# A change to a kernel

A Trainium2 kernel in raw Bass. Each change is traced through the code before it is run; then its result is given, and at the end why.

## The inputs

From the reference program:

~~~python
kernel_name = 'mk_xattn_ffn_d2_seqx_r4_3f2755'
~~~

The reference program's inputs, by name, type and shape:

~~~text
x: float32 [16, 128, 512]
ctx_2048: float32 [16, 128, 512]
L0_xattn_w_in: float32 [384, 128]
L0_xattn_b_in: float32 [384]
L0_xattn_w_out: float32 [128, 128]
L0_xattn_b_out: float32 [128]
L0_xattn_w_ct: float32 [128, 128]
L0_xattn_b_ct: float32 [128]
L0_ffn_weight1: bfloat16 [1408, 512]
L0_ffn_weight2: bfloat16 [1408, 512]
L0_ffn_weight3: bfloat16 [512, 1408]
L1_xattn_wq: float32 [512, 512]
L1_xattn_bq: float32 [512]
L1_xattn_wkv: float32 [1024, 512]
L1_xattn_bkv: float32 [1024]
L1_xattn_wp: float32 [512, 512]
L1_xattn_bp: float32 [512]
L1_ffn_gate_w: float32 [32, 512]
L1_ffn_bias: float32 [32]
L1_ffn_w_gate: float32 [32, 256, 512]
L1_ffn_w_up: float32 [32, 256, 512]
L1_ffn_w_down: float32 [32, 512, 256]
L1_ffn_sg: float32 [256, 512]
L1_ffn_su: float32 [256, 512]
L1_ffn_sd: float32 [512, 256]
~~~

## The kernel

This version passes the check below. Parts that the changes do not touch are left out, as marked.

~~~python
import math
from contextlib import ExitStack
import concourse.bass as bass
from concourse import mybir
ALU = mybir.AluOpType
ACT = mybir.ActivationFunctionType
AX = mybir.AxisListType
F32 = mybir.dt.float32
F16 = mybir.dt.float16
BF16 = mybir.dt.bfloat16
U32 = mybir.dt.uint32
P = 128
# ... lines 13 to 18 left out
QT = D // P
# ... lines 20 to 22 left out
KT = D // P
BLK = 64
WCOL = 3 * FF * D // P
# ... lines 26 to 49 left out
def phase_layer0_attention(nc, T, I):
    ctx = ExitStack()
    sb = lambda n, s, d: ctx.enter_context(nc.sbuf_tensor(n, s, d))
# ... lines 53 to 57 left out
    x, wn = T["x"], T["wn"]
# ... lines 59 to 65 left out
    bias = sb("bias0", [P, 5], F32)
# ... lines 67 to 84 left out
    ot = sb("o_t", [P, D], F32)
# ... lines 86 to 144 left out
    def ge(e, s, v):
        if not isinstance(v, int) or v > 0:
            e.wait_ge(s, v)
# ... lines 148 to 157 left out
    def chunk_cols(qt):
        lo, hi = max(0, qt * P - BAND), min(D, qt * P + P + BAND)
        return lo, hi, lo - (qt * P - BAND)
# ... lines 161 to 167 left out
    columns = lambda m: blocked(wn[:, bass.ds(m * CH, CH)])
# ... lines 169 to 171 left out
    MNB = MBLK // P
# ... lines 173 to 176 left out
    with nc.Block() as block:
        @block.sync
        def _(sp):
            load_x(sp, 0)
            sp.dma_start(w_in[:], I["w_in_t"].rearrange("e (c o) -> e c o", c=3)).then_inc(s_w, 16)
            sp.dma_start(bias[:, 0:3], I["b_in"]).then_inc(s_w, 16)
            sp.dma_start(bv_row[:], row(I["b_in_row"][2 * P:3 * P])).then_inc(s_w, 16)
            load_x(sp, 1)
            sp.dma_start(bias[:, 3:4], I["b_out"]).then_inc(s_wo, 16)
            sp.dma_start(bias[:, 4:5], I["b_ct"]).then_inc(s_wo, 16)
# ... lines 187 to 230 left out
        def _(pool):
# ... lines 232 to 243 left out
            def load_nf(m):
                src = I[("nf_w1", "nf_w2", "nf_w3")[m]]
                n = src.shape[1]
                pool.dma_start(wn[:, m * MCOL:(m + 1) * MCOL].rearrange("p (t n) -> p t n", n=n),
# ... lines 248 to 284 left out
        def _(act):
# ... lines 286 to 288 left out
            def root(lo, hi):
                act.wait_ge(s_mv, hi)
                act.activation(std[:, lo:hi], mv[:, lo:hi, 1:2], ACT.Sqrt, bias=T["eps"][:, 0:1]).then_inc(s_std, 1)
            root(0, 2)
            def first_part(i, b, k):
# ... lines 294 to 297 left out
                act.activation(parts[:, k, 0, :], G[k][:], ACT.Identity, bias=bias[:, k:k + 1]).then_inc(s_p1, 1)
# ... lines 299 to 301 left out
            def norm_x(i, b):
                ge(act, s_proj, 2 * i - 2)
                ge(act, s_vp, i - 1)
                act.activation(xn[:, b, :], x[:, i, :], ACT.Identity, bias=nmr[:, i, :], scale=rstd[:, i, :]).then_inc(s_xn, 1)
            def nf4_sign(m, g, k):
# ... lines 307 to 309 left out
                act.activation(above[:, g, k, :], lvl[:, g, :], ACT.Sign, bias=cut[:, k - NDV:k - NDV + 1]).then_inc(s_sg, 1)
            def exps(u, c):
# ... lines 312 to 314 left out
                act.activation(pt[:, c, :], SP[c % 2][:].rearrange("p a w -> p (a w)")[:, a:z], ACT.Exp, scale=D0 ** -0.5).then_inc(s_e, 1)
# ... lines 316 to 323 left out
            def relu(i):
                act.wait_ge(s_op, i + 1)
                ge(act, s_y, i)
                act.activation(ro[:], G[0][:], ACT.Relu, bias=bias[:, 3:4]).then_inc(s_ro, 1)
            def magnitudes(k):
# ... lines 329 to 332 left out
                act.activation(buf, blocked(wn[:, m * MCOL:(m + 1) * MCOL])[:, lo:hi, :], ACT.Abs).then_inc(s_abs, 1)
# ... lines 334 to 338 left out
            def square_sum(b):
                n = b - DVE_ROWS
                ge(act, s_rs2, n - 1)
                act.activation(unread[:, n % 2, :], x[:, b, :], ACT.Square, bias=negmean[:, b, :], accum_out=sqsum[:, b, :]).then_inc(s_rs2, 1)
# ... lines 343 to 361 left out
            act.activation(std[:, DVE_ROWS:NB], sqsum[:, DVE_ROWS:NB], ACT.Sqrt, scale=1.0 / D, bias=T["eps"][:, 0:1]).then_inc(s_std, 1)
# ... lines 363 to 402 left out
        def _(pe):
# ... lines 404 to 414 left out
            def smax(u, b, g, c):
                hp, qt = c // QT, c % QT
                lo, hi, off = chunk_cols(qt)
                m = M[c % 2]
                ge(pe, s_mx, 8 * u + c - 1)
                for k in range(2):
                    h = 4 * g + 2 * hp + k
                    mm = pe.matmul(m[:, k, off:off + hi - lo], qst[0:96, b, h, qt * P:qt * P + P],
# ... lines 423 to 427 left out
            def scores(u, b, g, c):
                kp, j = c // 4, c % 4
                h = 4 * g + j
                ge(pe, s_e, 8 * u + c - 1)
                s = SP[c % 2]
                a, z = kept(kp)
                pe.matmul(s[:].rearrange("p a w -> p (a w)")[:, a:z], identb[:],
                          mask[:].rearrange("p a w -> p (a w)")[:, a:z], start=True, stop=False)
                for k in range(2):
                    kt = 2 * kp + k
                    lo, hi, off = chunk_cols(kt)
                    mm = pe.matmul(s[:, k, off:off + hi - lo], kst[0:98, b, h, kt * P:(kt + 1) * P],
                                   qst[0:98, b, h, lo:hi], start=False, stop=(k == 1))
                mm.then_inc(s_s, 1)
            def pv(u, b, g, kp):
# ... lines 443 to 445 left out
                for k in range(2):
                    kt = 2 * kp + k
                    lo, hi, off = chunk_cols(kt)
                    for j in range(4):
                        mm = pe.matmul(O[32 * j:32 * j + 32, lo:hi], va[:, b, kt, 4 * g + j, :],
                                       pt[:, 4 * kp + j, k * WIN + off - kept(kp)[0]:k * WIN + off - kept(kp)[0] + hi - lo],
                                       start=(kt == 0), stop=(kt == QT - 1), skip_group_check=True)
# ... lines 453 to 470 left out
            def nf4_sum(m, g, ks):
# ... lines 472 to 476 left out
                for k in ks:
                    mm = pe.matmul(NF[:], ident16[:] if k < NDV else half16[:, k - NDV, :], above[:, g, k, :], start=(k == 0), stop=(k == NLV - 1), skip_group_check=True)
# ... lines 479 to 507 left out
            def body(j, i, b, first, last, final):
                for c in range(8):
# ... lines 510 to 519 left out
                    scores(2 * i, b, 0, c)
# ... lines 521 to 552 left out
                for c in range(8):
# ... lines 554 to 560 left out
                    scores(2 * i + 1, b, 1, c)
# ... lines 562 to 614 left out
        def _(dve):
# ... lines 616 to 636 left out
            def resid_part(i, k):
                dve.wait_ge(s_p1, 2 * i + k + 1)
                ge(dve, s_p3, 2 * i + k - 1)
                dve.scalar_tensor_tensor(out=resid[:, k, :], in0=G[k][:], scalar=bias[:, k:k + 1],
# ... lines 641 to 655 left out
            def take_max(u, g, c):
                hp, qt = c // QT, c % QT
                lo, hi, off = chunk_cols(qt)
                dve.wait_ge(s_smax, 8 * u + c + 1)
                if c == 0:
                    ge(dve, s_mT, u - 1)
                ge(dve, s_mx, 8 * u + c - 1)
                dve.nop(nofuse=True)
                for k in range(2):
                    at = 8 * hp + QT * k + qt
                    op = dve.tensor_tensor_reduce(masked[:, c % 2, k, off:off + hi - lo], M[c % 2][:, k, off:off + hi - lo], mask[:, k, off:off + hi - lo],
                                                  1.0, -3e38, ALU.add, ALU.max, mx[:, g, at:at + 1])
                op.then_inc(s_mx, 1)
# ... lines 669 to 692 left out
            def add_x(i):
                dve.wait_ge(s_ct, i + 1)
                dve.scalar_tensor_tensor(out=x[:, i, :], in0=G[1][:], scalar=bias[:, 4:5], in1=x[:, i, :],
# ... lines 696 to 709 left out
            def block_max(j):
# ... lines 711 to 715 left out
                dve.tensor_reduce(sc1[:, m * MNB + lo:m * MNB + hi], buf[:, :, 0:BLK // 8], AX.X, ALU.max).then_inc(s_am, 1)
# ... lines 717 to 721 left out
            def block_recip(lo, hi):
                at = slice(lo * MNB, hi * MNB)
                dve.wait_ge(s_am, 1 if lo == 0 else 5)
                chain(dve.tensor_scalar(rsc1[:, at], sc1[:, at], TINY, None, ALU.max))
                chain(dve.reciprocal(rsc1[:, at], rsc1[:, at]))
            def block_sums(lo, hi):
                dve.wait_ge(s_scr, 16 if lo == 0 else 32)
                dve.tensor_reduce(sums[0:SBP, lo:hi], sca[:, lo:hi].rearrange("p m s k -> p m (s k)"), AX.X, ALU.add).then_inc(s_sum, 1)
# ... lines 730 to 732 left out
            def block_scales(lo, hi):
# ... lines 734 to 738 left out
                chain(dve.tensor_reduce(t, a, AX.X, ALU.max, apply_absolute_value=True))
# ... lines 740 to 749 left out
            dve.tensor_reduce(sc1[:, 0:MNB], blocked(wn[:, 0:MCOL]), AX.X, ALU.max, apply_absolute_value=True).then_inc(s_am, 1)
# ... lines 751 to 754 left out
            for c in range(8):
                take_max(0, 0, c)
            max_parts(0, 0)
            for c in range(8):
                take_max(1, 1, c)
# ... lines 760 to 785 left out
            def body(j, i, b, first, last, final):
                second = isinstance(i, int) and i == 1
                for c in range(8):
                    if not final:
                        take_max(2 * i + 2, 0, c)
# ... lines 791 to 813 left out
                for c in range(8):
                    if not final:
                        take_max(2 * i + 3, 1, c)
# ... lines 817 to 852 left out
            dve.tensor_reduce(T["wmax"][:], rep[:, 0:2 * MBLK // P].rearrange("p (m k) -> p m k", m=2), AX.X, ALU.max,
# ... lines 854 to 859 left out
def attention_weights(nc, ctx, nat):
    sb = lambda n, s, d: ctx.enter_context(nc.sbuf_tensor(n, s, d))
    sem = lambda n: ctx.enter_context(nc.semaphore(n))
    return {
        "bank": ctx.enter_context(nc.psum_tensor("c_r0", [P, D], F32)),
# ... lines 865 to 871 left out
        "bqk": sb("c_bqk", [P, 2 * KT], F32),
        "bv": sb("c_bv", [P, D], F32),
        "bp": sb("c_bp", [P, D], F32),
        "wq_t": sb("c_wq_t", [P, KT, D], BF16),
        "mv": sb("c_mv", [P, NB, 2], F32),
        "std": sb("c_std", [P, NB, 1], F32),
        "rstd": sb("c_rstd", [P, NB, 1], F32),
        "s_w": sem("c_w"), "s_wr": sem("c_wrow_in"), "s_wch": sem("c_w_int"), "s_wi": sem("c_w_step"),
        "s_wT": sem("c_w_turn"), "s_wc": sem("c_w_copy"), "s_ctx": [sem("c_ctx0"), sem("c_ctx1")], "s_k": sem("c_k_mm"),
        "s_z": sem("c_zero"), "s_mv": sem("c_mv_done"), "s_std": sem("c_std_done"), "s_rstd": sem("c_rstd_done"),
    }
def load_attention_weights(sp, W, I):
    for m, name in enumerate(("wq", "wp")):
        sp.dma_start(W["nat"][:, m, :, :], I[name].rearrange("(o p) n -> p o n", p=P)).then_inc(W["s_w"], 16)
    sp.dma_start(W["kv"][:], I["wkv_t"].rearrange("(k p) n -> p k n", p=P)).then_inc(W["s_wr"], 16)
    sp.dma_start(W["bqk"][:, 0:KT], I["bq"]).then_inc(W["s_wr"], 16)
    sp.dma_start(W["bqk"][:, KT:2 * KT], I["bk"]).then_inc(W["s_wr"], 16)
    sp.dma_start(W["bv"][:], row(I["bv"])).then_inc(W["s_wr"], 16)
    sp.dma_start(W["bp"][:], row(I["bp"])).then_inc(W["s_wr"], 16)
CG = 2 * P
EARLY = NB - 4
def context_tiles(T):
# ... lines 894 to 900 stand in the diff
WEIGHT_PARTS = 9
def round_attention_weights(dve, W, ident, part):
    nat, s_wi = W["nat"], W["s_wi"]
    if part < 2:
        dve.wait_ge(W["s_w"], 32)
        dve.tensor_reduce(W["absmax"][:, part], nat[:, part], AX.X, ALU.max, apply_absolute_value=True).then_inc(s_wi, 1)
    elif part == 2:
        dve.wait_ge(s_wi, 2)
        dve.tensor_scalar(W["scale"][:], W["absmax"][:], 1.0 / 127.0, 1e-8, ALU.mult, ALU.max).then_inc(s_wi, 1)
        dve.wait_ge(s_wi, 3)
        dve.reciprocal(W["recip"][:], W["scale"][:]).then_inc(s_wi, 1)
    elif part < 5:
        m = part - 3
        dve.wait_ge(s_wi, 4)
        for t in range(KT):
            op = dve.tensor_scalar(nat[:, m, t, :], nat[:, m, t, :], W["recip"][:, m, t:t + 1], RND, ALU.mult, ALU.add)
        op.then_inc(s_wi, 1)
    elif part < 7:
        m = part - 5
        dve.wait_ge(s_wi, 5 + m)
        dve.tensor_scalar(W["int"][:, m], nat[:, m], -RND, None, ALU.add).then_inc(W["s_wch"], 1)
    elif part == 7:
# ... lines 923 to 927 left out
def phase_layer0_ffn(nc, T, I, W):
    ctx = ExitStack()
    sb = lambda n, s, d: ctx.enter_context(nc.sbuf_tensor(n, s, d))
# ... lines 931 to 934 left out
    x, wn, ident, identb, ones = T["x"], T["wn"], T["ident"], T["identb"], T["ones"]
# ... lines 936 to 968 left out
    def ge(e, s, val):
        if not isinstance(val, int) or val > 0:
            e.wait_ge(s, val)
# ... lines 972 to 1006 left out
    with nc.Block() as block:
# ... lines 1008 to 1013 left out
        def _(pool):
# ... lines 1015 to 1019 left out
            pool.memset(first_key_tiles(T), 0.0).then_inc(W["s_z"], 1)
        @block.tensor
        def _(pe):
# ... lines 1023 to 1030 left out
            for p, (what, n, _, _) in enumerate(order):
# ... lines 1032 to 1038 left out
                for t, (col, m, f) in enumerate(banks[n]):
                    mm = pe.transpose(bank16(PS[place(p)], BF16)[:, t * P:(t + 1) * P], wn[:, col:col + P], identb[:])
# ... lines 1041 to 1103 left out
        def _(act):
            copy = lambda d, s: act.activation(d, s, ACT.Copy)
            def root(gi):
                act.wait_ge(s_mv, GT * gi + GT)
                ge(act, s_rstd, 2 * gi)
                act.activation(std[:], mv[:, :, 1:2], ACT.Sqrt, bias=T["eps"][:, 0:1]).then_inc(s_std, 1)
            turned = 0
            for p, (what, n, _, _) in enumerate(order):
# ... lines 1112 to 1118 left out
                elif what == "x" and n % 2 == 0:
# ... lines 1120 to 1128 left out
            def body(g, last):
                for ft in range(FT):
# ... lines 1131 to 1133 left out
                    if ft == 4 and last:
                        act.wait_ge(W["s_mv"], 1)
                        act.activation(W["std"][:, 0:EARLY], W["mv"][:, 0:EARLY, 1:2], ACT.Sqrt, bias=T["eps"][:, 0:1]).then_inc(W["s_std"], 1)
# ... lines 1137 to 1145 left out
        def _(dve):
# ... lines 1147 to 1150 left out
            def rows(gi, t):
                return x[:, bass.ds(GT * gi + t, 1), :].rearrange("p o d -> p (o d)")
            def row_stats(gi, t):
                ge(dve, s_n, GT * gi)
                dve.bn_stats(stats[:, t, :], rows(gi, t)).then_inc(s_st, 1)
# ... lines 1156 to 1164 left out
            def split_rows(gi, t):
# ... lines 1166 to 1169 left out
                dve.tensor_scalar(xn[:, t % 2, :], rows(gi, t), mv[:, t, 0:1], rstd[:, t, :], ALU.subtract, ALU.mult).then_inc(s_n, 1)
# ... lines 1171 to 1177 left out
            dve.tensor_reduce(wm[:], PS[7][0:2, 0:P], AX.X, ALU.max).then_inc(s_wm, 1)
# ... lines 1179 to 1195 left out
            for p, (what, n, _, _) in enumerate(order):
# ... lines 1197 to 1201 left out
                elif what == "x" and n % 2 == 1:
# ... lines 1203 to 1212 left out
            def body(g, last):
                for ft in range(FT):
# ... lines 1215 to 1226 left out
                    else:
                        if ft < GT:
                            row_stats(g + 1, ft)
                        elif ft == GT + 1:
                            invert(g + 1)
                        elif ft > GT + 1 and ft < 2 * GT + 2:
# ... lines 1233 to 1238 left out
                for t in range(GT):
                    dve.scalar_tensor_tensor(out=rows(g, t), in0=O[t][:], scalar=hinv[:, 0:1], in1=rows(g, t),
                                             op0=ALU.mult, op1=ALU.add).then_inc(s_x2, 1)
                for t in range(0 if last else GT):
                    dve.wait_ge(s_x2, GT * g + GT + t + 1)
                    dve.bn_stats(T["stats"][:, bass.ds(GT * g + t, 1), :].rearrange("p o s -> p (o s)"), rows(g, t)).then_inc(s_st3, 1)
            groups(dve, body)
    ctx.close()
def phase_layer1_attention(nc, T, I, W):
    ctx = ExitStack()
    sb = lambda n, s, d: ctx.enter_context(nc.sbuf_tensor(n, s, d))
    sem = lambda n: ctx.enter_context(nc.semaphore(n))
    x, ident, identb, ones = T["x"], T["ident"], T["identb"], T["ones"]
    H, DH, SCALE = H1, D1, D1 ** -0.5
    GB = 2
    GN = GB * P
    NG = NB // GB
    w_int, w_s, diag, wkv, bqk, bv_row, bp_row = (W[k] for k in ("int", "scale", "diag", "kv", "bqk", "bv", "bp"))
    s_w, s_wr, s_wch = W["s_w"], W["s_wr"], W["s_wch"]
    wq_t, mv, std, rstd = (W[k] for k in ("wq_t", "mv", "std", "rstd"))
    wp_t = sb("c_wp_t", [P, KT, D], BF16)
    wp_row = sb("c_wp_row", [P, D], F32)
    ct = context_tiles(T)
    xn = sb("c_xn", [P, D], F32)
    am = sb("c_am", [P, 2], F32)
    rr = sb("c_rr", [P, 1], F32)
    xq = sb("c_xq", [P, 2, D], BF16)
    sxd = sb("c_sx_diag", [P, 2, P], F32)
    xqt = sb("c_xq_t", [P, KT, GN], BF16)
# ... lines 1268 to 1274 stand in the diff
    pr = sb("c_probs", [P, 2, 4, P], F32)
    sm = sb("c_sums", [P, 2, H], F32)
    pt = sb("c_probs_t", [P, 2, 4 * P], F32)
    oc = sb("c_o_t", [P, D], F32)
    rs = sb("c_o_recip", [P, H], F32)
    on = sb("c_o", [P, D], F32)
    oam = sb("c_o_am", [P, 2, 1], F32)
    orr = sb("c_o_rr", [P, 1], F32)
    oq = sb("c_oq", [P, D], BF16)
    oqt = sb("c_oq_t", [P, KT, P], BF16)
    od = sb("c_out", [P, D], F32)
    HL = NB - 4
    mvh = sb("c_next_mv", [P, HL, 2], F32)
    stdh = sb("c_next_std", [P, HL, 1], F32)
    rstdh = sb("c_next_rstd", [P, HL, 1], F32)
    ht = T["ht"]
    free_w = w_int[:].rearrange("p m t c -> p (m t c)").bitcast(F32)
    def next_rows(lo, hi):
        return free_k[:, lo * D:hi * D] if hi <= 8 else free_w[:, (lo - 8) * D:(hi - 8) * D]
    SB = [b[:].rearrange("p (j m) -> p j m", m=P) for b in T["gate_banks"]]
    TB = [ctx.enter_context(nc.psum_tensor(f"c_t{k}", [P, 4 * P], F32)) for k in range(2)]
    OB = ctx.enter_context(nc.psum_tensor("c_ob", [P, D], F32))
# ... lines 1297 to 1301 left out
    s_q, s_qs, s_qb, s_kc, s_v, s_vc = (sem(n) for n in
        ("c_q_mm", "c_q_scale", "c_q_bias", "c_k_copy", "c_v_mm", "c_v_copy"))
    s_S, s_nm, s_ex, s_T, s_pc, s_pv = (sem(n) for n in ("c_scores", "c_max", "c_exp", "c_p_turn", "c_p_copy", "c_pv"))
# ... lines 1305 to 1309 left out
    def ge(e, s, val):
        if not isinstance(val, int) or val > 0:
            e.wait_ge(s, val)
# ... lines 1313 to 1322 left out
    def k_at(ot):
        return (R[1], slice(0, GN)) if ot == 3 else (R[0], slice((ot % 2) * GN, (ot % 2 + 1) * GN))
# ... lines 1325 to 1327 left out
    with nc.Block() as block:
# ... lines 1329 to 1348 left out
        def _(pool):
            pool.wait_ge(s_xq, 2)
            pool.memset(kbd[1], 0.0).then_inc(s_z, 1)
# ... lines 1352 to 1363 left out
            pool.wait_ge(s_S, 4 * (NB - 2))
# ... lines 1365 to 1367 left out
        def _(pe):
# ... lines 1369 to 1374 left out
            def k_proj(g, par, ot):
                bank, at = k_at(ot)
# ... lines 1377 to 1379 left out
                elif ot == 2:
                    pe.wait_ge(s_vc, 2 * g + 2)
                elif ot == 3:
                    pe.wait_ge(s_xqc, 2 * g + 2)
                    pe.wait_ge(s_sxc, g + 1)
                for kt in range(KT):
                    mm = pe.matmul(bank[:, at], wkv[:, kt, ot * P:(ot + 1) * P], ct[:, par, kt, :],
                                   start=(kt == 0), stop=(kt == KT - 1))
                mm.then_inc(s_k, 1)
            def v_proj(g, par, bb, half):
# ... lines 1390 to 1394 left out
                for kt in (2 * half, 2 * half + 1):
                    mm = pe.matmul(R[1 - bb][:], ct[:, par, kt, bb * P:(bb + 1) * P], wkv[:, kt, D:2 * D],
                                   start=(kt == 0), stop=(kt == KT - 1), skip_group_check=True)
# ... lines 1398 to 1408 left out
            def sx_rows():
                for bb in range(GB):
# ... lines 1411 to 1419 left out
                    for kt in range(KT):
                        mm = pe.matmul(R[half][:, o * GN:(o + 1) * GN], wq_t[:, kt, ot * P:(ot + 1) * P], xqt[:, kt, :],
                                       start=(kt == 0), stop=(kt == KT - 1))
                mm.then_inc(s_q, 1)
            def piece(g, par, k):
                if k == 0:
                    k_proj(g, par, 0)
                    k_proj(g, par, 1)
                elif k == 1:
                    v_proj(g, par, 0, 0)
                elif k == 2:
                    v_proj(g, par, 0, 1)
                    v_proj(g, par, 1, 0)
                elif k == 3:
                    v_proj(g, par, 1, 1)
                    xq_turn(g, 0)
                elif k == 4:
                    xq_turn(g, 1)
                    sx_rows()
                    k_proj(g, par, 2)
                    k_proj(g, par, 3)
                elif k == 6:
# ... lines 1442 to 1451 stand in the diff
                for j in range(4):
                    mm = pe.transpose(TB[k % 2][:, j * P:(j + 1) * P], pr[:, k % 2, j, :], ident[:])
                mm.then_inc(s_T, 1)
            def pv(par, bb, ot):
                for j in range(4):
                    mm = pe.matmul(OB[32 * j:32 * j + 32, ot * P:(ot + 1) * P], v[:, par, bb, (4 * ot + j) * DH:(4 * ot + j + 1) * DH],
                                   pt[:, ot % 2, j * P:(j + 1) * P], start=True, stop=True, skip_group_check=True)
                mm.then_inc(s_pv, 1)
            def o_turn(i):
                pe.wait_ge(s_oc, i + 1)
                ge(pe, s_os, i)
                for t in range(KT):
                    mm = pe.transpose(R[2][:, t * P:(t + 1) * P], oc[:, t * P:(t + 1) * P], ident[:])
                mm.then_inc(s_on, 1)
            def oq_turn(i):
                pe.wait_ge(s_oq, i + 1)
                for t in range(KT):
                    mm = pe.transpose(bank16(R[2])[:, t * P:(t + 1) * P], oq[:, t * P:(t + 1) * P], identb[:])
                mm.then_inc(s_oqT, 1)
            def out(i):
                pe.wait_ge(s_oqc, i + 1)
                for t in range(KT):
                    mm = pe.matmul(R[2][:], oqt[:, t, :], wp_t[:, t, :], start=(t == 0), stop=(t == KT - 1))
                mm.then_inc(s_out, 1)
            def gate_part(it, ts):
                for t in ts:
                    pe.matmul(T["gate_banks"][it][:], T["shared"][2][1][:, t, it * P:(it + 1) * P], ht[:, t, 0:4 * P],
                              start=(t == 0), stop=False, skip_group_check=True)
# ... lines 1480 to 1485 left out
                for t in range(KT):
                    mm = pe.transpose(R[m % 2][:, t * P:(t + 1) * P], next_rows(m, m + 1)[:, t * P:(t + 1) * P], ident[:])
                mm.then_inc(s_ht, 1)
            v_proj(0, 0, 0, 0)
            v_proj(0, 0, 0, 1)
            for n in range(KT, 2 * KT):
                weight_turn(n)
            pe.wait_ge(s_wch, 3)
            for t in range(KT):
                mm = pe.matmul(R[2][:, t * P:(t + 1) * P], ones[:], diag[:, t, :], start=True, stop=True)
            mm.then_inc(s_wrow, 1)
            v_proj(0, 0, 1, 0)
            for k in range(3, 8):
                piece(0, 0, k)
            pe.wait_ge(s_wc, 2 * KT + 1)
            def body(g, par, first, last):
                for bb in range(GB):
                    i = 2 * g + bb
                    par1, bb1 = (par, 0) if bb == 1 else (1 - par, 1)
                    start = first and bb == 0
                    if bb == 0:
                        pe.wait_ge(s_kc, 4 * g + 4)
# ... lines 1508 to 1516 stand in the diff
                            turn(n - 1, 3)
                        if ot >= 2:
                            if ot == 2:
                                ge(pe, s_oc, i)
                            pe.wait_ge(s_pc, n - 1)
                            pv(par, bb, ot - 2)
                        elif not start:
                            pe.wait_ge(s_pc, n - 1)
                            pv(par1, bb1, ot + 2)
                        if not last:
                            piece(g + 1, 1 - par, 4 * bb + ot)
                        if ot == 0 and not start and not (first and bb == 1):
                            oq_turn(i - 2)
                        if ot == 1 and not start and not (first and bb == 1):
                            out(i - 2)
                        if ot == 2 and not start:
                            o_turn(i - 1)
                        if last and 4 * bb + ot >= 2:
                            for m in range(2):
                                next_turn(2 * (4 * bb + ot - 2) + m)
            pairs(pe, body)
            n = 4 * NB
# ... lines 1539 to 1545 left out
            o_turn(NB - 1)
            pe.wait_ge(s_sw, 64)
            pe.wait_ge(s_hc, 4)
            pe.wait_ge(s_ex, 4 * NB)
            gate_part(0, range(0, KT - 1))
            gate_part(1, range(0, 1))
            oq_turn(NB - 1)
            out(NB - 1)
            gate_part(1, range(1, KT - 1))
        @block.scalar
        def _(act):
            act.wait_ge(s_wr, 16 * 5)
            act.mul(bqk[:, 0:KT], bqk[:, 0:KT], SCALE).then_inc(s_std, 1)
            def weight_copy(n):
                m, t = n // KT, n % KT
                act.wait_ge(s_wT, n + 1)
                act.activation((wq_t, wp_t)[m][:, :, t * P:(t + 1) * P],
                               w_bank(n)[:, 0:D].rearrange("p (k c) -> p k c", c=P), ACT.Copy).then_inc(s_wc, 1)
            act.wait_ge(s_z, 1)
            act.wait_ge(s_std, 2)
            def k_copy(g, par, ot):
                bank, at = k_at(ot)
# ... lines 1568 to 1574 stand in the diff
            def xq_copy(g, bb):
                if bb == 0:
                    act.wait_ge(s_xqT, 2 * g + 1)
                else:
                    act.wait_ge(s_sx, g + 1)
                ge(act, s_q, 2 * g)
                act.activation(xqt[:, :, bb * P:(bb + 1) * P], bank16(R[1])[:, 0:D].rearrange("p (k c) -> p k c", c=P),
                               ACT.Copy).then_inc(s_xqc, 1)
            def sx_copy(g):
                ge(act, s_qs, 2 * g)
                act.activation(sx_row[:], R[1][:, GN:2 * GN], ACT.Copy).then_inc(s_sxc, 1)
            def q_bias(g, par, half):
                act.wait_ge(s_qs, 2 * g + half + 1)
                for o in range(2):
# ... lines 1589 to 1600 stand in the diff
                    sx_copy(g)
# ... lines 1602 to 1607 stand in the diff
            def o_copy(i):
                act.wait_ge(s_pv, 4 * i + 4)
                ge(act, s_on, i)
                act.activation(oc[:], OB[:], ACT.Copy).then_inc(s_oc, 1)
            def oq_copy(i):
                act.wait_ge(s_oqT, i + 1)
# ... lines 1614 to 1620 stand in the diff
                    act.wait_ge(s_wrow, 1)
                    act.activation(wp_row[:], R[2][:], ACT.Copy).then_inc(s_wc, 1)
            q_bias(0, 0, 0)
            act.wait_ge(s_z, 2)
            def next_copy(m):
                act.wait_ge(s_ht, m + 1)
                act.activation(ht[:, :, m * P:(m + 1) * P], R[m % 2][:].rearrange("p (k c) -> p k c", c=P), ACT.Copy).then_inc(s_hc, 1)
            def body(g, par, first, last):
                for bb in range(GB):
                    i = 2 * g + bb
                    start = first and bb == 0
                    for ot in range(KT):
                        n = 4 * i + ot
                        if ot == 1 and not start and not (first and bb == 1):
# ... lines 1635 to 1654 stand in the diff
                        if last and 4 * bb + ot >= 2:
                            for m in range(2):
                                next_copy(2 * (4 * bb + ot - 2) + m)
            pairs(act, body)
            oq_copy(NB - 2)
            o_copy(NB - 1)
            oq_copy(NB - 1)
        @block.vector
        def _(dve):
            QS = 5
            def row_scale(g, bb):
                i = 2 * g + bb
                c0 = QS * i
                ge(dve, s_sx, g)
                ge(dve, s_xq, i)
                dve.tensor_scalar(xn[:], x[:, i, :], mv[:, i, 0:1], rstd[:, i, :], ALU.subtract, ALU.mult).then_inc(s_ch, 1)
                dve.wait_ge(s_ch, c0 + 1)
                dve.tensor_reduce(am[:, 0:1], xn[:], AX.X, ALU.max, apply_absolute_value=True).then_inc(s_ch, 1)
                dve.wait_ge(s_ch, c0 + 2)
                dve.tensor_scalar(am[:, 1:2], am[:, 0:1], 1.0 / 127.0, 1e-8, ALU.mult, ALU.max).then_inc(s_ch, 1)
                dve.wait_ge(s_ch, c0 + 3)
                dve.reciprocal(rr[:], am[:, 1:2]).then_inc(s_ch, 1)
# ... lines 1677 to 1687 left out
            def q_scale(g, half):
                dve.wait_ge(s_q, 2 * g + half + 1)
                dve.wait_ge(s_sxc, g + 1)
                ge(dve, s_qb, 2 * g + half)
                for o in range(2):
                    ot = 2 * half + o
                    op = dve.scalar_tensor_tensor(out=qs[:, o, :], in0=R[half][:, o * GN:(o + 1) * GN],
                                                  scalar=w_s[:, 0, ot:ot + 1], in1=sx_row[:], op0=ALU.mult, op1=ALU.mult)
                op.then_inc(s_qs, 1)
            def early_piece(g, par, k):
                if k == 3:
                    v_copy(g, par, 0)
                elif k == 4:
                    v_copy(g, par, 1)
            def late_piece(g, k):
                if k == 0:
                    row_scale(g, 0)
                elif k == 1:
                    row_round(g, 0)
                    row_scale(g, 1)
                elif k == 2:
                    row_round(g, 1)
# ... lines 1710 to 1718 stand in the diff
                dve.tensor_copy(pt[:, k % 2, :], TB[k % 2][:]).then_inc(s_pc, 1)
            OS = 4
            def o_norm(i, bb):
                c0 = OS * i
                dve.wait_ge(s_on, i + 1)
                ge(dve, s_om, i)
                dve.reciprocal(rs[:], sm[:, bb, :]).then_inc(s_rs, 1)
                dve.wait_ge(s_rs, i + 1)
                ge(dve, s_oq, i)
                dve.tensor_tensor(on[:].rearrange("p (h d) -> p h d", d=DH), R[2][:].rearrange("p (h d) -> p h d", d=DH),
                                  rs[:].rearrange("p (h o) -> p h o", o=1).broadcast_to((P, H, DH)), ALU.mult).then_inc(s_om, 1)
                dve.wait_ge(s_om, i + 1)
                dve.tensor_reduce(orr[:], on[:], AX.X, ALU.max, apply_absolute_value=True).then_inc(s_och, 1)
            def o_round(i, bb):
                c0 = OS * i
                dve.wait_ge(s_och, c0 + 1)
                ge(dve, s_os, i - 1)
                dve.tensor_scalar(oam[:, bb, :], orr[:], 1.0 / 127.0, 1e-8, ALU.mult, ALU.max).then_inc(s_och, 1)
                dve.wait_ge(s_och, c0 + 2)
                dve.reciprocal(orr[:], oam[:, bb, :]).then_inc(s_och, 1)
                dve.wait_ge(s_och, c0 + 3)
                dve.tensor_scalar(on[:], on[:], orr[:, 0:1], RND, ALU.mult, ALU.add).then_inc(s_och, 1)
# ... lines 1741 to 1756 left out
            row_scale(0, 0)
            row_round(0, 0)
            v_copy(0, 0, 0)
            row_scale(0, 1)
            row_round(0, 1)
            for b in range(EARLY, NB):
                dve.bn_stats(T["stats"][:, b, :], x[:, b, :]).then_inc(s_st4, 1)
            dve.wait_ge(s_st4, NB - EARLY)
            for b in range(EARLY, NB):
                op = dve.bn_aggr(mv[:, b, :], T["stats"][:, b, :])
            op.then_inc(s_mv, 1)
            v_copy(0, 0, 1)
            q_scale(0, 0)
            dve.wait_ge(s_std, 3)
            dve.reciprocal(rstd[:, EARLY:NB], std[:, EARLY:NB]).then_inc(s_rstd, 1)
            dve.wait_ge(s_rstd, 2)
            dve.wait_ge(s_wc, 2 * KT + 1)
            def body(g, par, first, last):
                for bb in range(GB):
                    i = 2 * g + bb
                    start = first and bb == 0
                    for ot in range(KT):
# ... lines 1779 to 1785 stand in the diff
                            early_piece(g + 1, 1 - par, 4 * bb + ot)
                        if ot == 0 and not start and not (first and bb == 1):
                            o_round(i - 2, bb)
                        if ot >= 1:
                            p_copy(n - 1, ot - 1)
                        elif not start:
                            p_copy(n - 1, 3)
                        if ot == 2 and not start and not (first and bb == 1):
                            add_x(i - 2)
                        if isinstance(g, int) and g == NG - 2 and bb == 1 and ot == 2:
                            dve.wait_ge(s_st, HL)
                            for b in range(HL):
                                op = dve.bn_aggr(mvh[:, b, :], T["stats"][:, b, :])
                            op.then_inc(s_hm, 1)
                        if not last:
                            late_piece(g + 1, 4 * bb + ot)
                        if ot == 3 and not start:
                            o_norm(i - 1, 1 - bb)
                        if last and bb == 0 and ot == 0:
                            dve.wait_ge(s_hsd, 1)
                            dve.reciprocal(rstdh[:], stdh[:]).then_inc(s_hr, 1)
            pairs(dve, body)
# ... lines 1808 to 1816 left out
def phase_layer1_moe(nc, T, I, out):
    ctx = ExitStack()
    sb = lambda n, s, d: ctx.enter_context(nc.sbuf_tensor(n, s, d))
    sem = lambda n: ctx.enter_context(nc.semaphore(n))
# ... lines 1821 to 1844 left out
    def ge(e, s, val):
        if not isinstance(val, int) or val > 0:
            e.wait_ge(s, val)
# ... lines 1848 to 1851 left out
    gwt, bias, sgu, sd = (dst for _, dst in T["shared"])
# ... lines 1853 to 1892 left out
    GB = T["gate_banks"]
# ... lines 1894 to 1900 left out
    XB = [b[:].rearrange("p (t c) -> p t c", t=2) for b in GB]
    LAST = YB + GB
    H2 = D // 2
    rows_of = [slice(0, S0), slice(0, S1)]
# ... lines 1905 to 1926 left out
    with nc.Block() as block:
        @block.gpsimd
        def _(pool):
# ... lines 1930 to 1949 left out
            def gather(e, buf, q):
                here = isinstance(e, int) and e < 4
                pool.wait_ge(s_lst, 5 * q + (3 if here else 5))
                if here:
                    at, at_pair = gidx[:, e:e + 1], gpair[:, e // 2:e // 2 + 1]
                else:
                    at, at_pair = gst[:, buf, 0:1], gsp[:, buf // 2, 0:1]
# ... lines 1957 to 1964 left out
                pool.indirect_dma_start(xg[:, buf, :], None, h_dram,
                                        bass.IndirectOffsetOnAxis(ap=at, axis=0)).then_inc(s_gt[buf], 16)
# ... lines 1967 to 1988 left out
            def body(q, first, build, last):
                if build:
                    quad_vals(q + 2)
                for k in range(4):
# ... lines 1993 to 1995 left out
                    elif not last:
# ... lines 1997 to 2032 left out
        def _(pe):
            def lists_half(q, half):
# ... lines 2035 to 2038 left out
                for tl in range(HT):
                    for jj in range(4):
                        mm = pe.matmul(LB[32 * jj:32 * jj + NV, 0:CAP], vq[:, half * HT + tl, jj, :], oh[:, half, tl, jj, :],
                                       start=(half == 0 and tl == 0), stop=(half == 1 and tl == HT - 1), skip_group_check=True)
                mm.then_inc(s_lm, 1)
            def lists_turn(q):
# ... lines 2045 to 2047 left out
                for k in range(2):
                    mm = pe.matmul(LTB[S1 * k:S1 * k + S1, 1, :], lsb[:, S0:CAP], ident[:], start=True, stop=True, skip_group_check=True)
                mm.then_inc(s_ltn, 1)
            def shared_gate(j, part=[(it, t) for it in range(IT) for t in range(KT)], skip=False):
                ge(pe, s_si, 2 * j)
                for it, t in part:
                    mm = pe.matmul(GB[it][:], sgu[:, t, it * P:(it + 1) * P], ht[:, t, j * GT:(j + 1) * GT],
                                   start=(t == 0), stop=(t == KT - 1), skip_group_check=skip)
# ... lines 2056 to 2063 left out
            def logits():
                pe.wait_ge(s_tc, 4)
                for t in range(KT):
                    for j in range(NG):
                        mm = pe.matmul(LB[NE * j:NE * j + NE, :], gwt[:, t, :], ht[:, t, j * GT:(j + 1) * GT],
                                       start=(t == 0), stop=(t == KT - 1), skip_group_check=True)
# ... lines 2070 to 2090 left out
            def count_earlier():
                pe.wait_ge(s_k, 7)
                pe.wait_ge(s_ch, MASKED)
                pe.matmul(LB[:], tri[:], maskb[:].rearrange("p b e -> p (b e)"), start=True, stop=False, skip_group_check=True)
                for b in range(NB - 1):
                    mm = pe.matmul(LB[:, (b + 1) * NE:], oneb[:], maskb[:, b:b + 1, :].broadcast_to((P, NB - 1 - b, NE)),
                                   start=False, stop=(b == NB - 2), skip_group_check=True)
# ... lines 2098 to 2130 left out
            def down(e, par):
                pe.wait_ge(s_wd[par], 8 * (e - par) + 16)
                pe.wait_ge(s_it, e + 1)
                for a in range(2):
# ... lines 2135 to 2138 left out
                    for it in range(IT):
                        if a == 0:
                            mm = pe.matmul(YB[0][:], it_[:, par, it, 0:S0], wd[:, par, it, :], start=(it == 0), stop=(it == IT - 1))
                        else:
                            for k in range(2):
                                mm = pe.matmul(YB[1][S1 * k:S1 * k + S1, 0:H2], it_[:, par, it, S0:CAP], wd[:, par, it, k * H2:(k + 1) * H2],
                                               start=(it == 0), stop=(it == IT - 1), skip_group_check=True)
# ... lines 2146 to 2166 left out
            def body(q, first, build, last):
                for k in range(4):
# ... lines 2169 to 2172 left out
                    elif not last:
# ... lines 2174 to 2190 left out
        def _(act):
            act.wait_ge(s_mv, 1)
            act.activation(std[:], mv[:, :, 1:2], ACT.Sqrt, bias=T["eps"][:, 0:1]).then_inc(s_std, 1)
# ... lines 2194 to 2199 left out
            act.activation(tmp[1][:], tmp[0][:], ACT.Exp, scale=-1.0).then_inc(s_act, 1)
            act.wait_ge(s_ch, 2)
            act.activation(tmp[2][:], tmp[0][:], ACT.Ln).then_inc(s_act, 1)
            def shared_silu(j):
                for it in range(IT):
                    act.wait_ge(s_g, 2 * j + it + 1)
                    ge(act, s_y, 4 * j - 4)
                    act.activation(si[:, j % 2, it, :], GB[it][:], ACT.Silu).then_inc(s_si, 1)
# ... lines 2208 to 2228 left out
            def weigh(e, par):
                for a in range(2):
# ... lines 2231 to 2236 left out
                    else:
                        for k in range(2):
                            part = slice(S1 * k, S1 * k + S1)
# ... lines 2240 to 2263 left out
        def _(dve):
# ... lines 2265 to 2294 left out
            def list_done(q):
# ... lines 2296 to 2307 left out
                for k in range(2):
                    lanes = slice(S1 * k, S1 * k + S1)
# ... lines 2310 to 2344 left out
            chain(dve.tensor_tensor(em[:], sc[:], bias[:].rearrange("p (o e) -> p o e", o=1).broadcast_to((P, NB, NE)), ALU.add))
# ... lines 2346 to 2359 left out
            chain(dve.tensor_reduce(den[:], sc[:], AX.X, ALU.add))
# ... lines 2361 to 2402 left out
            def body(q, first, build, last):
                for k in range(4):
# ... lines 2405 to 2416 left out
                    elif build and k == 2:
# ... lines 2418 to 2423 left out
def build(nc, I, out):
    with ExitStack() as ctx:
        sb = lambda n, s, d: ctx.enter_context(nc.sbuf_tensor(n, s, d))
        T = {
            "ctx": ctx,
            "x": sb("x_sb", [P, NB, D], F32),
            "ident": sb("ident", [P, P], F32),
            "identb": sb("identb", [P, P], BF16),
            "ones": sb("ones", [P, P], F32),
# ... lines 2433 to 2438 left out
        with nc.sbuf_tensor("nf4_w", [P, WCOL], BF16) as wn, ExitStack() as kept, ExitStack() as ahead:
            T["wn"] = wn
            phase_layer0_attention(nc, T, I)
            nat = kept.enter_context(nc.sbuf_tensor("c_wnat", [P, 2, KT, D], F32))
            T["gate_banks"] = [kept.enter_context(nc.psum_tensor(f"d_sg{k}", [P, D], F32)) for k in range(2)]
            W = attention_weights(nc, ahead, nat)
            phase_layer0_ffn(nc, T, I, W)
            T["ht"] = wn[:].bitcast(F32)[:, 0:KT * NB * P].rearrange("p (k t) -> p k t", k=KT)
# ... lines 2447 to 2455 left out
def host_layout(inp):
# ... lines 2457 to 2461 left out
    rows = np.concatenate([turn, P + turn, 2 * P + np.arange(P)])
    tiles = lambda w: c(w.transpose(0, 2, 1).reshape(w.shape[0], -1, P, w.shape[1]).transpose(0, 2, 1, 3))
    return {
        "x": c(a["x"]),
        "ctx": c(a["ctx_2048"]),
        "w_in_t": c(wi[rows].T),
        "b_in": c(bi[rows].reshape(3, P).T),
# ... lines 2469 to 2501 left out
~~~

## The check

Each version is built for the chip and then run in the instruction-level simulator with its race detector on. The run must end, and the outputs must be finite and agree with the reference within bounds. A version can fail by a data race, a semaphore race, a deadlock, NaN or inf, wrong values, a read of memory that it has not written, or a refusal by the build. The simulator fills memory that was never written with NaN and refuses most reads of bytes that still belong to an earlier tile.

## Change 1, to the kernel above

~~~diff
--- before.py
+++ after.py
@@ -894,7 +894,7 @@
     n = KT * 2 * 4 * P
     return T["wn"][:].bitcast(F32)[:, n:n + 2 * KT * CG].rearrange("p (a k t) -> p a k t", a=2, k=KT)
 def first_key_tiles(T):
-    return T["wn"][:].bitcast(F32)[:, 0:KT * 2 * 4 * P].rearrange("p (o b j c) -> p o b j c", o=KT, b=2, j=4)
+    return T["wn"][:].bitcast(F32)[:, 0:KT * 2 * 2 * P].rearrange("p (o b s c) -> p o b s c", o=KT, b=2, s=2)
 def load_context(sp, T, I, W, g, par):
     src = I["ctx_t"].rearrange("(k p) t -> p k t", p=P)
     sp.dma_start(context_tiles(T)[:, par, :, :], src[:, :, bass.ds(g * CG, CG)]).then_inc(W["s_ctx"][par], 16)
@@ -1268,7 +1268,7 @@
     sx_row = sb("c_sx_row", [P, GN], F32)
     qs = sb("c_q_scaled", [P, 2, GN], F32)
     qt = sb("c_q_t", [P, 2, KT, GN], F32)
-    kbd = [first_key_tiles(T), sb("c_k_diag", [P, KT, GB, 4, P], F32)[:]]
+    kbd = [first_key_tiles(T), sb("c_k_diag", [P, KT, GB, 2, P], F32)[:]]
     free_k = sb("c_next_rows", [P, 8 * D], F32)
     v = sb("c_v", [P, 2, GB, D], F32)
     nm = sb("c_negmax", [P, 2, 4], F32)
@@ -1442,10 +1442,15 @@
                     q_proj(g, 0)
                 elif k == 7:
                     q_proj(g, 1)
-            def scores(n, par, bb, ot):
-                ge(pe, s_ex, n - 1)
-                pe.matmul(SB[ot % 2][:], qt[:, par, ot, bb * P:(bb + 1) * P], kbd[par][:, ot, bb, :, :],
-                          start=True, stop=True).then_inc(s_S, 1)
+            def score_pair(n, par, bb, ot):
+                ge(pe, s_ex, n)
+                for o in range(2):
+                    for a in range(2):
+                        rows = slice(64 * a, 64 * a + 64)
+                        mm = pe.matmul(SB[a][:, 2 * o:2 * o + 2, :], qt[rows, par, ot + o, bb * P:(bb + 1) * P],
+                                       kbd[par][rows, ot + o, bb, :, :], start=True, stop=True, skip_group_check=True)
+                        if o == 1:
+                            mm.then_inc(s_S, 1)
             def turn(n, k):
                 pe.wait_ge(s_ex, n + 1)
                 ge(pe, s_pc, n - 1)
@@ -1508,9 +1513,10 @@
                         pe.wait_ge(s_vc, 2 * g + 2)
                     for ot in range(KT):
                         n = 4 * i + ot
-                        if bb == 0 and ot % 2 == 0:
-                            pe.wait_ge(s_qb, 2 * g + ot // 2 + 1)
-                        scores(n, par, bb, ot)
+                        if ot % 2 == 0:
+                            if bb == 0:
+                                pe.wait_ge(s_qb, 2 * g + ot // 2 + 1)
+                            score_pair(n, par, bb, ot)
                         if ot >= 1:
                             turn(n - 1, ot - 1)
                         elif not start:
@@ -1568,7 +1574,7 @@
                 act.wait_ge(s_k, 4 * g + max(ot + 1, 2))
                 for j in range(4):
                     rows = slice(32 * j, 32 * j + 32)
-                    op = act.activation(kbd[par][rows, ot, :, j, :],
+                    op = act.activation(kbd[par][rows, ot, :, j % 2, :],
                                         bank[rows, at].rearrange("p (b m) -> p b m", b=GB),
                                         ACT.Identity, bias=bqk[rows, KT + ot:KT + ot + 1])
                 op.then_inc(s_kc, 1)
@@ -1589,12 +1595,8 @@
                     ot = 2 * half + o
                     op = act.activation(qt[:, par, ot, :], qs[:, o, :], ACT.Identity, bias=bqk[:, ot:ot + 1])
                 op.then_inc(s_qb, 1)
-            def piece(g, par, k):
-                if k == 0:
-                    k_copy(g, par, 0)
-                elif k == 1:
-                    k_copy(g, par, 1)
-                elif k == 3:
+            def rows_piece(g, k):
+                if k == 3:
                     xq_copy(g, 0)
                 elif k == 4:
                     xq_copy(g, 1)
@@ -1602,6 +1604,12 @@
                     if isinstance(g, int) and g == 0:
                         act.wait_ge(s_mv, 2)
                         act.activation(std[:, EARLY:NB], mv[:, EARLY:NB, 1:2], ACT.Sqrt, bias=T["eps"][:, 0:1]).then_inc(s_std, 1)
+            def key_piece(g, par, k):
+                if k == 0:
+                    k_copy(g, par, 0)
+                elif k == 1:
+                    k_copy(g, par, 1)
+                elif k == 4:
                     k_copy(g, par, 2)
                 elif k == 5:
                     k_copy(g, par, 3)
@@ -1614,7 +1622,8 @@
                 ge(act, s_out, i)
                 act.activation(oqt[:], bank16(R[2])[:, 0:D].rearrange("p (k c) -> p k c", c=P), ACT.Copy).then_inc(s_oqc, 1)
             for k in range(8):
-                piece(0, 0, k)
+                rows_piece(0, k)
+                key_piece(0, 0, k)
                 if k == 1:
                     for n in range(KT, 2 * KT):
                         weight_copy(n)
@@ -1635,20 +1644,27 @@
                             oq_copy(i - 2)
                         if ot == 3 and bb == 1 and not last:
                             q_bias(g + 1, 1 - par, 0)
-                        act.wait_ge(s_nm, n + 1)
+                        if ot % 2 == 0:
+                            act.wait_ge(s_nm, n + 1)
                         ge(act, s_T, n - 1)
                         if ot == 0:
                             ge(act, s_rs, i - 1)
                         for j in range(4):
-                            op = act.activation(pr[:, ot % 2, j, :], SB[ot % 2][:, j, :], ACT.Exp, bias=nm[:, ot % 2, j:j + 1],
+                            if ot % 2 == 0 and j == 2:
+                                act.wait_ge(s_nm, n + 2)
+                            at = 2 * (ot % 2) + j % 2
+                            op = act.activation(pr[:, ot % 2, j, :], SB[j // 2][:, at, :], ACT.Exp, bias=nm[:, j // 2, at:at + 1],
                                                 accum_out=sm[:, bb, 4 * ot + j:4 * ot + j + 1])
                         op.then_inc(s_ex, 1)
-                        if ot == 0 and bb == 0:
+                        if ot == 1 and bb == 0:
                             q_bias(g, par, 1)
                         if ot == 1 and not start:
                             o_copy(i - 1)
                         if not last:
-                            piece(g + 1, 1 - par, 4 * bb + ot)
+                            rows_piece(g + 1, 4 * bb + ot)
+                            if ot % 2 == 1:
+                                key_piece(g + 1, 1 - par, 4 * bb + ot - 1)
+                                key_piece(g + 1, 1 - par, 4 * bb + ot)
                         if isinstance(g, int) and g == NG - 2 and bb == 1 and ot == 3:
                             act.wait_ge(s_hm, 1)
                             act.activation(stdh[:], mvh[:, :, 1:2], ACT.Sqrt, bias=T["eps"][:, 0:1]).then_inc(s_hsd, 1)
@@ -1710,9 +1726,10 @@
                 elif k == 6:
                     q_scale(g, 0)
             def take_max(n, ot):
-                dve.wait_ge(s_S, n + 1)
-                ge(dve, s_ex, n - 1)
-                dve.tensor_reduce(nm[:, ot % 2, :], SB[ot % 2][:], AX.X, ALU.max, negate=True).then_inc(s_nm, 1)
+                ge(dve, s_ex, n)
+                for a in range(2):
+                    dve.wait_ge(s_S, n + a + 1)
+                    dve.tensor_reduce(nm[:, a, :], SB[a][:], AX.X, ALU.max, negate=True).then_inc(s_nm, 1)
             def p_copy(n, k):
                 dve.wait_ge(s_T, n + 1)
                 ge(dve, s_pv, n - 1)
@@ -1779,7 +1796,8 @@
                         n = 4 * i + ot
                         if ot == 2 and not start and not (first and bb == 1):
                             out_scale(i - 2, bb)
-                        take_max(n, ot)
+                        if ot % 2 == 0:
+                            take_max(n, ot)
                         if ot == 0 and bb == 0:
                             q_scale(g, 1)
                         if not last:
~~~

### Trace

1. Hunks in order.
 - `first_key_tiles`: view of `wn` halved to `KT*2*2*P` F32 columns, axes o,b,s,c.
 - `kbd[1]`: `c_k_diag` becomes `[P, KT, GB, 2, P]`.
 - PE `scores` becomes `score_pair`: four half-height matmuls into `SB[0]` and `SB[1]`, two increments of `s_S`.
 - PE body: one call per even `ot`.
 - ACT `k_copy`: block index `j % 2`.
 - ACT `piece` split into `rows_piece` and `key_piece`; the prologue calls both.
 - ACT body: `s_nm` waits, bank and column of the exp input, `q_bias` at `ot == 1`, key pieces at odd `ot`.
 - DVE `take_max`: two reduces, `nm[:, a, :]`; called on even `ot`.

2. Sizes. The `wn` view is now 4*2*2*128 = 2048 F32 columns instead of 4096. `context_tiles` still starts at `n = KT * 2 * 4 * P` = 4096, so there is no overlap, only a gap. `c_k_diag` falls from 16 KiB to 8 KiB per partition. Space shrinks, so no sum is needed.

3. Who fills the key tiles? Head j of tile ot sits in rows 32j..32j+31. `k_copy` writes `[rows, ot, :, j % 2, :]`: j=0 gives rows 0-31 s=0, j=1 rows 32-63 s=1, j=2 rows 64-95 s=0, j=3 rows 96-127 s=1. The other blocks need zeros. `pool.memset(first_key_tiles(T), 0.0)` covers all of `kbd[0]` through the same function, and `pool.memset(kbd[1], 0.0)` all of the other. ACT waits `s_z` 1 before the prologue copies and `s_z` 2 before the body. The destination [32, 2, 128] matches the source "p b m". No unwritten byte is read.

4. Scores by hand, o=1, a=1: rows 64..127 of `qt[par, ot+1]` against `kbd[rows, ot+1, bb]`, 2*128 = 256 columns, into `SB[1][:, 2:4, :]`. Column s=0 sees only rows 64-95 (j=2), s=1 only rows 96-127 (j=3). So head j of tile ot+o lands in `SB[j//2]` at index 2o + j%2. ACT reads `SB[j // 2][:, at, :]` with `at = 2 * (ot % 2) + j % 2`: ot=3, j=2 gives SB[1], index 2. It agrees. `nm[:, a, :]` is four maxima of `SB[a]`, and the bias is `nm[:, j // 2, at:at + 1]`. The output slots `pr[:, ot % 2, j]` and `sm[.., 4*ot+j]` keep their meaning.

5. Does the second `start=True` in a bank damage the first half? The Trainium skill (PSUM page) says the flag clears written-bits over the bank, not data. Each matmul here is a complete group, so nothing accumulates afterwards. The o=0 halves survive.

6. Row tiles: do two of them share a bank? The skill (PSUM page) makes writes from different row tiles into one bank a collision. Here `a` chooses both rows and bank, so rows 0-63 write only SB[0] and rows 64-127 only SB[1]. Operands start at partition 0 or 64 on both sides, output at 0; K is 64, M is 128, N is 256 F32, half a bank. These are legal positions. The following transposes write `TB`, a different bank.

7. Score semaphores, block i, n=4i. The o=1 matmuls increment in order a=0, a=1, and matmuls complete in program order by the skill's TensorE page. `s_S` n+1 therefore means SB[0] is complete, n+2 SB[1]. `take_max` waits `n + a + 1`: exact. Two pairs per block give 4 counts, as before; `s_nm` likewise. ACT waits n+1 before j=0 and n+2 before j=2, so it never reads SB[1] while DVE does. On odd `ot` both counts are already met.

8. Overwrites. The next pair (n even) waits `ge(pe, s_ex, n)`, meaning exp n-1 is complete; that exp followed both reduces through `s_nm`. `nm` is rewritten after the same `s_ex` n on DVE. At n=0 the waits are skipped and nothing is outstanding. `pr` remains guarded by `s_T` n-1. All closed.

9. Do the stronger waits on `s_ex` create a cycle? At ot=0 PE and DVE need exp 4i-1. It needs `s_T` 4i-2, from turn 4i-3, issued in iteration ot=2 of the block before. It also follows `q_bias(g + 1, 1 - par, 0)` in the bb=1, ot=3 trip, which needs `q_scale` from DVE ot=2 and `q_proj` from PE ot=2; both are earlier trips. At ot=2 they need exp 4i+1, which needs `s_T` 4i, turn 4i-1, issued at PE ot=0 after the pair; `oq_copy(i-2)` before it needs PE ot=0 and DVE `o_round` at ot=0. No cycle.

10. Moved `q_bias(g, par, 1)`: PE needs `s_qb` 2g+2 at bb=0, ot=2. ACT issues it at ot=1 after exp 4i+1, and its `s_qs` 2g+2 comes from DVE `q_scale(g, 1)` at ot=0. It writes tiles 2,3 of `qt`, while the running pair reads tiles 0,1. The pair at ot=0 waits 2g+1. Good.

11. Moved key copies. At ACT ot=1, bb=0, copies 0 and 1 wait `s_k` counts produced by PE piece 0 at ot=0. Before them ACT runs `o_copy(i - 1)`, waiting `s_pv` 4i, supplied by PE's `pv` at ot=1. For bb=1, copies 2 and 3 need `k_proj` 2,3 in piece 4 (ot=0); `k_proj` 3 waits `s_xqc` and `s_sxc`, which `rows_piece(.,4)` still supplies at ot=0, and `s_vc` comes from DVE at ot=0. PE reuses R[0] in `v_proj(., 1, 0)` at ot=2 and in `q_proj` 0 at ot=2, after the copies in ACT order. No deadlock in these paths.

12. Does a reuse of R[0] or R[1] lean on the old place of a copy? The waits of `v_proj` and `q_proj` are in left-out lines. The prologue runs these pieces with no exp in between, so the exp order could not have guarded them there. The old copy 1 also came after exp 4i+1, so `s_ex` did not cover it at ot=2 either. For copy 2, ordering formerly followed from exp order as well; its explicit wait is not printed. Destination `kbd[1 - par]` was last read by group g-1, whose exps ACT has already passed.

13. `pool.wait_ge(s_S, 4 * (NB - 2))`: the count is now reached at ot=2 of block NB-3 instead of ot=3, so it no longer covers PE work of that ot=2 trip, `q_proj` 0 among it. What Pool writes next is left out. All score reads before block NB-2 are covered with either counting. PE later waits `s_sw` 64, but the printed lines do not tie that to this Pool wait. This stays a residual risk, not a finding.

14. Last group. No pieces run; `next_copy` writes `ht` over the first columns of `wn` from ot=2 on. The smaller `kbd[0]` reduces the overlap. `next_turn` 2 at ot=3 depends on ACT's copies at ot=2, following exp 4i+2, which PE's pair at ot=2 has already fed. Closed.

15. Forecast: layout, head mapping, counts and bank ownership agree. The riskiest new access is the rewriting of both score banks per pair; `ge(pe, s_ex, n)` with the exps' wait on `s_nm` n+2 closes it. Residual doubt lies in the hidden waits of steps 12 and 13. A pass is expected.

Verdict before the run: it passes the check (chance of passing: 86 in 100).

### Result

The version passed the check. It also gave the right result on a Trainium2 chip.

## Why change 1 passed

A near version deadlocked:

~~~text
DeadlockException: Deadlock detected!
simulate(): machine quiescent with 6 timeline(s) still parked — deadlock:
  Core 0: PE waits for ACT, ACT waits for PE.
  The program has branches, so an instruction said to be still to come may never run.
  Core 0: PE is stuck at I-6393 (EventSemaphore, just before kernel.py:1386): c_xq_copy (Sem221) is 3 and must be >= 4. ACT I-7782 (Activation, kernel.py:1587) would add 1, but comes 2 instructions after I-7779, where ACT is stuck; 8 more instructions would add to it.
[cut]
~~~

From that version to this one:

~~~diff
--- before.py
+++ after.py
@@ -1596,10 +1596,6 @@
                     op = act.activation(qt[:, par, ot, :], qs[:, o, :], ACT.Identity, bias=bqk[:, ot:ot + 1])
                 op.then_inc(s_qb, 1)
-            def piece(g, par, k):
-                if k == 0:
-                    k_copy(g, par, 0)
-                elif k == 1:
-                    k_copy(g, par, 1)
-                elif k == 3:
+            def rows_piece(g, k):
+                if k == 3:
                     xq_copy(g, 0)
                 elif k == 4:
@@ -1609,4 +1605,10 @@
                         act.wait_ge(s_mv, 2)
                         act.activation(std[:, EARLY:NB], mv[:, EARLY:NB, 1:2], ACT.Sqrt, bias=T["eps"][:, 0:1]).then_inc(s_std, 1)
+            def key_piece(g, par, k):
+                if k == 0:
+                    k_copy(g, par, 0)
+                elif k == 1:
+                    k_copy(g, par, 1)
+                elif k == 4:
                     k_copy(g, par, 2)
                 elif k == 5:
@@ -1621,5 +1623,6 @@
                 act.activation(oqt[:], bank16(R[2])[:, 0:D].rearrange("p (k c) -> p k c", c=P), ACT.Copy).then_inc(s_oqc, 1)
             for k in range(8):
-                piece(0, 0, k)
+                rows_piece(0, k)
+                key_piece(0, 0, k)
                 if k == 1:
                     for n in range(KT, 2 * KT):
@@ -1658,7 +1661,9 @@
                         if ot == 1 and not start:
                             o_copy(i - 1)
-                        if ot % 2 == 1 and not last:
-                            piece(g + 1, 1 - par, 4 * bb + ot - 1)
-                            piece(g + 1, 1 - par, 4 * bb + ot)
+                        if not last:
+                            rows_piece(g + 1, 4 * bb + ot)
+                            if ot % 2 == 1:
+                                key_piece(g + 1, 1 - par, 4 * bb + ot - 1)
+                                key_piece(g + 1, 1 - par, 4 * bb + ot)
                         if isinstance(g, int) and g == NG - 2 and bb == 1 and ot == 3:
                             act.wait_ge(s_hm, 1)
~~~

The easiest place to break was the ACT side of the next group's work. PE's piece 4, at `bb == 1`, `ot == 0`, contains `k_proj(g, par, 3)`, which waits `pe.wait_ge(s_xqc, 2 * g + 2)`. For group 1 that is 4, the value in the near version's message: `c_xq_copy` is 3 and must be >= 4.

The near version postponed the whole of piece 4, `xq_copy(g, 1)` included, to `ot == 1`, after `o_copy(i - 1)`. With i = 1, that copy waits `s_pv` 4. The fourth `pv` is issued by PE at `ot == 1`, behind the blocked `k_proj`. So PE waits for the copy, and ACT waits for PE before reaching it. The message names PE's wait and says that ACT is stuck at I-7779, 2 instructions before the increment at I-7782. That ACT's wait is the `s_pv` one is likely, as the detail is cut.

The passing version calls `rows_piece(g + 1, 4 * bb + ot)` at every `ot`. The `xq_copy` and `sx_copy` of piece 4 therefore stay at `ot == 0`, before `o_copy`, and of the pieces only key copies move. The rule comes from the code: each queue is in order, so an increment must not sit behind a wait that needs its consumer to advance past the consumer's own wait for that increment.

The score matmuls of the two row tiles do not collide in PSUM because `SB[a]` keeps each row tile in its own bank.

The trace in hindsight. The forecast was right. Step 11 decided it: `rows_piece(.,4)` "still supplies at ot=0" the `s_xqc` and `s_sxc` counts, while `o_copy(i - 1)` needs `pv` from `ot == 1`. It did not spell out the cycle that the opposite placement makes. Step 11's "after the copies in ACT order" does not order PE's reuse of R[0]; step 12 took that up, but its waits are left out. Step 13 also rested on left-out Pool lines. The pass settles, for the simulated run, that neither doubt became a race or wrong values; the chip run gave the right result but does not prove the absence of a race.

To carry over. When copies are postponed or batched on one engine's queue, check for each moved increment whether a wait now ahead of it needs the engine that consumes it; here `xq_copy` had to stay ahead of `o_copy` while the key copies could move behind it.
